# A change to a kernel

A Trainium2 kernel in raw Bass. Each change is traced through the code before it is run; then its result is given, and at the end why.

## The inputs

From the reference program:

~~~python
kernel_name = 'mk_recurrent_d1_jaxref_r4_c70a21'
~~~

The reference program's inputs, by name, type and shape:

~~~text
L0_attn_x: float32 [4, 1024, 256]
L0_attn_W_q: float32 [256, 256]
L0_attn_W_k: float32 [256, 256]
L0_attn_W_v: float32 [256, 256]
L0_attn_W_o: float32 [256, 256]
L0_ffn_wqkv: float32 [2, 256, 1536]
L0_ffn_q_scale: float32 [2, 64]
L0_ffn_k_scale: float32 [2, 64]
L0_ffn_wo: float32 [2, 512, 256]
L0_ffn_ln_g: float32 [2, 256]
L0_ffn_ln_b: float32 [2, 256]
L0_ffn_w1: float32 [2, 256, 1364]
L0_ffn_b1: float32 [2, 1364]
L0_ffn_w2: float32 [2, 682, 256]
L0_ffn_b2: float32 [2, 256]
~~~

## The kernel

This version passes the check below. Parts that the changes do not touch are left out, as marked.

~~~python
import numpy as np
import concourse.bass as bass
from concourse import mybir
from contextlib import ExitStack
F32 = mybir.dt.float32
F32R = mybir.dt.float32r
BF16 = mybir.dt.bfloat16
ALU = mybir.AluOpType
ACT = mybir.ActivationFunctionType
AX = mybir.AxisListType
P = 128
D = 256
KD = D // P
BATCH, SEQ = 4, 1024
TOK = BATCH * SEQ
TILES = TOK // P
TPB = SEQ // P
SUP = 4
SUPERS = TILES // SUP
ST_ROWS = BATCH * (SEQ + 1)
CH, CD = 16, 16
GH = 4
CG = CH // GH
CS = CD ** -0.5
VW = 32
PAIRS = [(0, 0), (0, 1), (0, 2), (1, 0), (1, 1), (2, 0)]
SHIFT_ROW = len(PAIRS) * CD
SROWS = SHIFT_ROW + 2
SLOTS = 3
LOADS = 2 * len(PAIRS) + 1
LAYERS = 2
LH, LD = 8, 64
INNER = LH * LD
KI = INNER // P
HID = 682
HC = 6
QK_SCALE = 8.0
NEG = -1e30
WHOLE = HID // P
# ... lines 40 to 42 left out
ONE = 1
# ... lines 44 to 52 left out
    qs, ks, vin, _, _ = K.stacks
# ... lines 54 to 61 left out
        sb = lambda n, s, d: c.enter_context(nc.sbuf_tensor(n, s, d))
        ps = lambda n, s, d: c.enter_context(nc.psum_tensor(n, s, d))
        mine = []
        def sem(name):
            mine.append(c.enter_context(nc.semaphore(name)))
            return mine[-1]
        wst = sb("p1_wst", [P, KD, 768], F32)
        whi = sb("p1_whi", [P, KD, 768], F32R)
        wlo = sb("p1_wlo", [P, KD, 768], F32R)
# ... lines 71 to 76 left out
        thi = sb("p1_thi", [P, 2, KD, SUP * P], F32R)
        tlo = sb("p1_tlo", [P, 2, KD, SUP * P], F32R)
# ... lines 79 to 81 left out
        pT = ps("p1_pT", [P, KD, 512], F32)
        pQ = ps("p1_pQ", [P, 4, 512], F32)
        pV = ps("p1_pV", [P, 2, 2, D], F32)
        w_loaded, w_hi, w_split, masked = sem("p1_w_loaded"), sem("p1_w_hi"), sem("p1_w_split"), sem("p1_masked")
        x_loaded = [sem(f"p1_x_loaded{i}") for i in range(2)]
# ... lines 87 to 90 left out
        t_ready, t_hi, t_lo = sem("p1_t_ready"), sem("p1_t_hi"), sem("p1_t_lo")
# ... lines 92 to 98 left out
        block = c.enter_context(nc.Block())
        def steps(e, first, step):
            first()
            with e.Fori(0, SUPERS // 2 - 1) as it:
                for j in range(2):
                    step(it * 2 + j, j, it, False)
            step(SUPERS - 2, 0, SUPERS // 2 - 1, False)
            step(SUPERS - 1, 1, SUPERS // 2 - 1, True)
# ... lines 107 to 132 left out
            def step(s, j, it, final):
                store_xn(s, j, it)
                if not final and not (isinstance(s, int) and s >= SUPERS - 2):
                    sp.dma_start(xin[:, j], x_t[s + 2]).then_inc(x_loaded[j], 16)
                rest_of(s, j, it)
# ... lines 138 to 153 left out
            def step(s, j, it, final):
                if not final:
                    rstd_of(s + 1, 1 - j)
                for g in range(CG):
                    pool.wait_ge(part1, ONE + s * CG + g + 1)
                    pool.tensor_tensor(parts[:, g, 2], rest[:, g], parts[:, g, 1],
                                       ALU.subtract).then_inc(part2, 1)
# ... lines 161 to 177 left out
        def _(act):
            act.wait_ge(w_loaded, ONE + 32)
            act.activation(whi[:, :, :], wst[:, :, :], ACT.Copy).then_inc(w_hi, 1)
            def hi_of(s, j):
                act.wait_ge(t_ready, ONE + s + 1)
                act.activation(thi[:, j], pT[:, :, :], ACT.Copy).then_inc(t_hi, 1)
            def step(s, j, it, final):
                for g in range(CG):
                    u = s * CG + g
                    act.wait_ge(q_ready, ONE + u + 1)
                    act.wait_ge(part_stored[g], ONE + s * 16)
                    act.activation(parts[:, g, 0], pQ[:, g], ACT.Copy).then_inc(part0, 1)
                    act.wait_ge(rest_ready, ONE + CG + u + 1)
                    act.activation(parts[:, g, 1], rest[:, g], ACT.Copy).then_inc(part1, 1)
                    if g == CG - 2 and not final:
                        hi_of(s + 1, 1 - j)
            steps(act, lambda: hi_of(0, 0), step)
# ... lines 195 to 214 left out
            def lo_of(s, j):
                dve.wait_ge(t_hi, ONE + s + 1)
                dve.tensor_tensor(tlo[:, j], pT[:, :, :], thi[:, j].bitcast(F32), ALU.subtract).then_inc(t_lo, 1)
# ... lines 218 to 318 left out
        sb = lambda n, s, d: c.enter_context(nc.sbuf_tensor(n, s, d))
        ps = lambda n, s, d: c.enter_context(nc.psum_tensor(n, s, d))
        mine = []
        def sem(name):
            mine.append(c.enter_context(nc.semaphore(name)))
            return mine[-1]
# ... lines 325 to 337 left out
        pO = ps("ca_pO", [P, 512], F32)
# ... lines 339 to 347 left out
        block = c.enter_context(nc.Block())
# ... lines 349 to 374 left out
            def step(n, u, it, started, more):
                for i, k in enumerate(DIAGONAL):
                    if i == SPREAD_AT and more:
                        spread(u + 1, it)
                    for pair in range(2):
                        p = pr[:, k % 2, pair, :, 0:P]
                        pool.wait_ge(p_ready, ONE + 2 + n * 2 * NSTEP + 2 * k + pair + 1)
                        pool.sem_inc(K.passed, 1)
                        pool.affine_select(out=p, in_=p, compare_op=ALU.is_ge, fill=0.0, base=0,
                                           pattern=[[0, 2], [1, P]], channel_multiplier=-1).then_inc(cut, 1)
# ... lines 385 to 403 left out
            def step(n, u, it, started, more):
                at, _ = plan(started, more)
                if n and n - 1 + SLOTS < ITERS:
                    sp.wait_ge(s_ready, ONE + n * 2 * NSTEP)
                    load(n - 1 + SLOTS, (u - 1) % SLOTS)
                for job, kind, half in sum(at, []):
                    if kind == "out":
                        store(n - half, half, n * RJ + job + 1)
                    elif kind == "shift":
                        place_shift((u + 1) % SLOTS, n * RJ + job + 1)
# ... lines 414 to 511 left out
            def step(n, u, it, started, more):
                for k in range(NSTEP):
                    q0, w = span(k)
                    for pair in range(2):
                        act.wait_ge(s_ready, ONE + n * 2 * NSTEP + 2 * k + pair + 1)
                        act.wait_ge(pv_done, ONE + n * NSTEP + max(k - 1, 0))
                        act.activation(pr[:, k % 2, pair, :, 0:w], pS[:, pair, :, 0:w], ACT.Exp,
                                       scale=CS).then_inc(p_ready, 1)
                    if k == 0 and started:
                        copy_out(n - 1, 1)
                    if k == TPB // 2:
                        copy_out(n, 0)
# ... lines 524 to 591 left out
def load_h(sp, F, layer, X, s, j):
    r0 = (2 * layer + 1) * ST_ROWS + s * SUP * P + s * SUP // TPB + 1
    for cols, first in ((slice(0, P), r0), (slice(P, D), r0 - 1)):
        sp.dma_start(F.hh[:, j, :, cols], X[bass.ds(first, SUP * P), cols].rearrange("(n p) d -> p n d", p=P))\
          .then_inc(F.sems["h_loaded"][j], 16)
def score_place(h):
    return 2 * (h // 4) + h % 2, h // 2 % 2
def phase_window(nc, K, W, F, layer, X, wqkv, wo, qk_scales, w1):
    NW = TILES
# ... lines 601 to 603 left out
    base, masks = K.base, K.masks
    S = W.sems
    g0 = layer * NW
    def steps(e, step):
        with e.Fori(0, NW // 4 - 1) as it:
            for j in range(4):
                step(it * 4 + j, j, it)
        for j in range(4):
            step(NW - 4 + j, j, NW // 4 - 1)
# ... lines 613 to 621 left out
    with nc.Block() as block:
# ... lines 623 to 653 left out
            def step(w, j, it):
                if isinstance(w, int) and w == NW - 4:
                    start_feed()
                sp.wait_ge(S["x1_ready"], ONE + 2 + g0 + w + 1)
                sp.dma_start(X[bass.ds(stage_row(2 * layer + 1, w), P), :], x1[:, j % 2])\
                  .then_inc(S["x1_stored"][j % 2], 16)
                nxt = ahead(w, j, it, 4)
                if nxt:
                    load(*nxt)
# ... lines 663 to 667 left out
        def _(pool):
# ... lines 669 to 679 left out
            def add(w, j, it):
# ... lines 681 to 701 left out
            def step(w, j, it):
                nxt = ahead(w, j, it, 2)
                if nxt:
                    pool.wait_ge(S["pn_ready"], ONE + 2 * (g0 + w) + 2)
                rope(nxt)
            steps(pool, step)
        @block.scalar
        def _(act):
            act.dma_start(scales[:, :, :], qk_scales[layer][None].broadcast_to([P, 4, LD])).then_inc(S["w_loaded"], 16)
            act.dma_start(wo_st[:, :, :], wo[layer].rearrange("(k p) n -> p k n", p=P)).then_inc(S["w_loaded"], 16)
            def turned(w, j, it):
# ... lines 713 to 721 left out
            def exps(w, j, it, hf):
                act.wait_ge(S["max_ready"], ONE + 2 * (g0 + w) + hf + 1)
                for h in range(4 * hf, 4 * hf + 4):
                    bank, slot = score_place(h)
# ... lines 726 to 790 left out
        def _(dve):
            def split(i, lo, st, hi):
                dve.wait_ge(S["w_hi"], ONE + 4 * layer + i + 1)
                dve.tensor_tensor(lo, st, hi.bitcast(F32), ALU.subtract).then_inc(S["w_split"], 1)
            def lo_of(w, j, it):
                dve.wait_ge(S["t_hi"], ONE + g0 + w + 1)
                dve.tensor_tensor(tlo[:, j % 2], pX[:, 3, 0:D].rearrange("p (k t) -> p k t", k=KD),
                                  thi[:, j % 2].bitcast(F32), ALU.subtract).then_inc(S["t_lo"], 1)
# ... lines 799 to 884 left out
        def _(pe):
# ... lines 886 to 891 left out
            def project(w, j, it):
                pe.wait_ge(S["t_lo"], ONE + g0 + w + 1)
                for z in range(3):
# ... lines 895 to 908 left out
                    terms = [(t, m, k) for k in range(KD) for t, m in ((thi, qkv_hi), (thi, qkv_lo), (tlo, qkv_hi))]
# ... lines 910 to 933 left out
            def attend(w, j, it):
                last = min(w + 3, NW) if isinstance(w, int) else w + 3
# ... lines 936 to 955 left out
            def turn_k(w, j, it):
                last = min(w + 2, NW) if isinstance(w, int) else w + 2
# ... lines 958 to 963 left out
            def turn_q(w, j, it):
                last = min(w + 2, NW) if isinstance(w, int) else w + 2
# ... lines 966 to 969 left out
            def output(w, j, it):
                pe.wait_ge(S["ot_hi"], ONE + g0 + w + 1)
                terms = [(oth, m, k) for k in range(KI) for m in (wo_hi, wo_lo)] + [(otl, wo_hi, k) for k in range(KI)]
# ... lines 973 to 978 left out
            def score(w, j, it, hf):
# ... lines 980 to 984 left out
                for c in (2 * hf, 2 * hf + 1):
                    for r in range(2):
                        rows = slice(r * LD, (r + 1) * LD)
                        bank, slot = score_place(2 * c + r)
# ... lines 989 to 1001 left out
            pe.wait_ge(S["w_split"], ONE + 4 * layer + 4)
            pe.sem_inc(K.passed, 1)
            def step(w, j, it):
                a1, a2, a3 = (ahead(w, j, it, n) for n in (1, 2, 3))
                if a2:
                    project(*a2)
                attend(w, j, it)
                if a3:
                    turn_h(*a3)
                if a1:
                    score(*a1, 0)
# ... lines 1013 to 1019 stand in the diff
    (w2_st, w2_hi, w2_lo, b1a, b1g, lng, lnb, b2t, hh, xr, stt, mv, ve, rstd, hn, hf, thi, tlo, gl, af,
     ahi, alo, xb, x2, pT, pH, pO) = F.tensors
# ... lines 1022 to 1037 stand in the diff
        half = slice(3 * P * part, (3, WHOLE)[part] * P)
        return w[:, :, 0:TAIL_COL].rearrange("p k (z c) -> p k z c", z=2)[:, :, :, half]
    with nc.Block() as block:
        @block.sync
        def _(sp):
            def load(dst, src, columns=False, sem="w_loaded"):
                sp.dma_start(dst, src, allow_slow_non_contiguous=columns).then_inc(S[sem], 16)
            def row(stage, s):
                return stage * ST_ROWS + s * N + s * SUP // TPB + 1
            load(lng[:, :], ln_g[layer].rearrange("(k p) -> p k", p=P), True, sem="ln_loaded")
            load(lnb[:, :], ln_b[layer].rearrange("(k p) -> p k", p=P), True, sem="ln_loaded")
# ... lines 1049 to 1059 left out
            def load_x(s, j):
                sp.dma_start(xr[:, j], X[bass.ds(row(2 * layer + 1, s), N), :].rearrange("(n p) d -> p n d", p=P))\
                  .then_inc(S["x_loaded"][j], 16)
            def store(s, j):
                sp.wait_ge(S["x2_ready"], ONE + 2 + SUP * (g0 + s + 1))
                sp.dma_start(X[bass.ds(row(2 * layer + 2, s), N), :].rearrange("(n p) d -> p n d", p=P), x2[:, j])\
                  .then_inc(S["x2_stored"][j], 16)
            load_x(0, 0)
# ... lines 1068 to 1073 stand in the diff
                    load_h(sp, F, layer, X, s + 2, j)
                store(s - 1, 1 - j)
                if within(s, 1) is not None:
                    sp.wait_ge(S["xb_ready"], ONE + g0 + s)
                    load_x(s + 1, 1 - j)
            steps(sp, step)
            for j in range(2):
                sp.wait_ge(S["x2_stored"][j], ONE + (layer + 1) * (NS // 2) * 16)
            sp.sem_inc(K.passed, 1)
        @block.gpsimd
        def _(pool):
# ... lines 1085 to 1096 left out
            def low(s, j, ch):
                u = (g0 + s) * HC + ch
                pool.wait_ge(S["a_hi"], ONE + u + 1)
                pool.tensor_tensor(alo[:, j, ch], af[:, ch % 2], ahi[:, j, ch].bitcast(F32), ALU.subtract)\
                    .then_inc(S["a_lo"], 1)
            rstd_of(0, 0)
            rstd_of(1, 1)
            def body(s, j, it):
                for ch in range(WHOLE):
                    low(s, j, ch)
                    if ch == 1 and within(s, 2) is not None:
                        rstd_of(s + 2, j)
            body(0, 0, 0)
# ... lines 1110 to 1119 stand in the diff
            for part in range(3):
                act.activation(chunks_of(w1_hi, part), chunks_of(w1_st, part), ACT.Copy).then_inc(S["w_hi"], 1)
            def turned(s, j):
                act.wait_ge(S["t_ready"], ONE + g0 + s + 1)
                act.wait_ge(S["t_lo"], ONE + g0 + s)
                for k in range(KD):
                    ins = act.activation(hf[:, k], pT[:, k], ACT.Identity, bias=lnb[:, k:k + 1], scale=lng[:, k:k + 1])
                    ins.then_inc(S["hf_ready"], 1)
                act.wait_ge(S["hf_ready"], ONE + KD * (g0 + s + 1))
                act.activation(thi[:, j], hf[:, :, :], ACT.Copy).then_inc(S["t_hi"], 1)
            def gelus(s, j, midway=lambda: None):
                for ch in range(HC):
                    if ch == HC // 2:
                        midway()
                    u = (g0 + s) * HC + ch
                    act.wait_ge(S["g_ready"], ONE + u + 1)
                    act.wait_ge(S["act_ready"], ONE + u + 1)
                    rows = slice(0, P) if ch < WHOLE else slice(GATE_ROW, GATE_ROW + TAIL)
                    act.activation(gl[rows, ch % 2], pH[rows, ch % 2, 1], ACT.Gelu, bias=b1g[rows, ch:ch + 1])\
# ... lines 1139 to 1144 stand in the diff
            act.activation(w2_hi[:, :, :], w2_st[:, :, :], ACT.Copy).then_inc(S["w_hi"], 1)
            gelus(0, 0, lambda: turned(1, 1))
            def step(s, j, it):
                if within(s, 1) is not None:
# ... lines 1149 to 1155 stand in the diff
                dve.wait_ge(S["h_loaded"][j], ONE + (layer * (NS // 2) + it + 1) * 32)
                for n in range(SUP):
                    dve.bn_stats(stt[:, j, n], hh[:, j, n]).then_inc(S["stats"], 1)
                dve.wait_ge(S["stats"], ONE + (g0 + s) * SUP + SUP)
                dve.sem_inc(K.passed, 1)
# ... lines 1161 to 1168 left out
            def lo_of(s, j):
                dve.wait_ge(S["t_hi"], ONE + g0 + s + 1)
                dve.tensor_tensor(tlo[:, j], hf[:, :, :], thi[:, j].bitcast(F32), ALU.subtract).then_inc(S["t_lo"], 1)
            def gated(s, j, ch):
# ... lines 1173 to 1175 left out
                if ch < WHOLE:
                    dve.scalar_tensor_tensor(af[:, ch % 2], pH[:, ch % 2, 0], b1a[:, ch:ch + 1], gl[:, ch % 2],
                                             ALU.add, ALU.mult).then_inc(S["act_ready"], 1)
                else:
                    rows = slice(GATE_ROW, GATE_ROW + TAIL)
                    for row0 in (0, GATE_ROW):
                        ins = dve.scalar_tensor_tensor(af[row0:row0 + TAIL, ch % 2], pH[0:TAIL, ch % 2, 1],
                                                       b1a[rows, ch:ch + 1], gl[rows, ch % 2], ALU.add, ALU.mult)
                    ins.then_inc(S["act_ready"], 1)
            def tail_low(s, j):
                u = (g0 + s) * HC + WHOLE
                rows = slice(GATE_ROW, GATE_ROW + TAIL)
# ... lines 1188 to 1201 stand in the diff
                    if within(s, 2) is not None:
                        if ch == 2:
# ... lines 1204 to 1209 stand in the diff
                dve.wait_ge(S["w_hi"], ONE + 4 * layer + part + 1)
                dve.tensor_tensor(chunks_of(w1_lo, part), chunks_of(w1_st, part), chunks_of(w1_hi, part).bitcast(F32),
                                  ALU.subtract).then_inc(S["w_split"], 1)
# ... lines 1213 to 1218 left out
            dve.wait_ge(S["w_hi"], ONE + 4 * layer + 4)
            dve.tensor_tensor(w2_lo[:, :, :], w2_st[:, :, :], w2_hi[:, :, :].bitcast(F32), ALU.subtract)\
               .then_inc(S["w_split"], 1)
# ... lines 1222 to 1228 left out
            tail_low(0, 0)
            def step(s, j, it):
                if within(s, 1) is not None:
# ... lines 1232 to 1237 stand in the diff
        def _(pe):
# ... lines 1239 to 1244 stand in the diff
                ins.then_inc(S["t_ready"], 1)
            def up(s, j, midway=lambda: None):
                pe.wait_ge(S["t_lo"], ONE + g0 + s + 1)
                for ch in range(HC):
# ... lines 1249 to 1251 left out
                    pe.wait_ge(S["act_ready"], ONE + u + 1)
                    for half in range(2) if ch < WHOLE else (1,):
                        col = half * HA + ch * P if ch < WHOLE else TAIL_COL
                        cols = slice(col, col + P)
                        terms = [(m, t, k) for k in range(KD) for m, t in ((w1_hi, thi), (w1_hi, tlo), (w1_lo, thi))]
                        for i, (m, t, k) in enumerate(terms):
# ... lines 1258 to 1265 stand in the diff
                    ts = slice(n * P, (n + 1) * P)
                    terms = [(t, m, ch) for ch in range(WHOLE) for t, m in ((ahi, w2_hi), (ahi, w2_lo), (alo, w2_hi))]
                    terms += [(ahi, w2_hi, WHOLE), (ahi, w2_lo, WHOLE)]
                    for i, (t, m, ch) in enumerate(terms):
# ... lines 1270 to 1275 stand in the diff
                pe.wait_ge(S["w_split"], ONE + 4 * layer + 3)
                turn(1, 1)
            up(0, 0, midway)
            pe.wait_ge(S["w_split"], ONE + 4 * layer + 4)
            pe.sem_inc(K.passed, 1)
            def step(s, j, it):
# ... lines 1282 to 1420 stand in the diff
    sems.update({n: [c.enter_context(nc.semaphore(f"{prefix}{n}{i}")) for i in range(k)] for n, k in rings.items()})
    return sems
def start_at_one(e, sems):
    for s in sems:
        for x in (s if isinstance(s, list) else [s]):
            e.sem_inc(x, ONE)
# ... lines 1427 to 1434 stand in the diff
        sb("xt", [P, 4, D], F32), sb("hs", [P, 4, P], F32),
        sb("thi", [P, 2, KD, P], F32R), sb("tlo", [P, 2, KD, P], F32R),
        sb("qk", [P, 2, 2 * INNER], F32), sb("sq", [P, 2 * INNER], F32),
# ... lines 1438 to 1440 left out
        sb("v", [P, 4, INNER], F32), sb("kt", [P, KI, 2, P], F32), sb("qt", [P, KI, P], F32),
        sb("sm", [P, LH, 2 * P], F32), sb("nmax", [P, LH], F32), sb("sums", [P, LH], F32), sb("rsum", [P, LH], F32),
        sb("pe", [P, LH, 2 * P], F32), sb("pn", [P, LH, 2 * P], F32), sb("pt", [P, 4, 512], F32),
# ... lines 1444 to 1451 stand in the diff
        sb("b1a", [P, HC], F32), sb("b1g", [P, HC], F32), sb("lng", [P, KD], F32), sb("lnb", [P, KD], F32),
        sb("b2t", [P, D], F32), F.hh, sb("xr", [P, 2, SUP, D], F32),
        sb("stt", [P, 2, SUP, 6], F32), sb("mv", [P, 2, SUP, 2], F32), sb("ve", [P, 2, SUP], F32),
        sb("rstd", [P, 2, SUP], F32), sb("hn", [P, 2, SUP, D], F32), sb("hf", [P, KD, N], F32),
        sb("thi", [P, 2, KD, N], F32R), sb("tlo", [P, 2, KD, N], F32R), sb("gl", [P, 2, N], F32),
# ... lines 1457 to 1462 stand in the diff
        X = nc.dram_tensor("X", [(2 * LAYERS + 1) * ST_ROWS, D], F32, kind="Internal").ap()
        QKP = nc.dram_tensor("QKP", [BATCH * CG, P, 3, SEQ], BF16, kind="Internal").ap()
        VA = nc.dram_tensor("VA", [BATCH, CG, P, TPB, GH * CD], F32, kind="Internal").ap()
        AO = nc.dram_tensor("AO", [TOK, D], F32, kind="Internal").ap()
        K = Named()
        K.passed = c.enter_context(nc.semaphore("passed"))
        K.ident = sb("ident", [P, P], F32)
        K.identb = sb("identb", [P, P], BF16)
        K.mhalf = sb("mhalf", [P, 2 * LH], F32)
        K.zeros = sb("zeros", [(2 * LAYERS + 1) * BATCH, D], F32)
        K.masks = sb("masks", [P, 3, 2 * P], F32)
        K.base = sb("base", [P, TPB, 4, LD], F32)
        WS = semaphores(c, nc, "w_", (
# ... lines 1476 to 1478 left out
            "pt_first", "pt_last", "kt_ready", "kt_copied", "qt_ready", "qt_copied", "ot_ready", "ot_hi", "ot_lo",
            "tc_ready", "qkn_ready", "s_ready", "wo_ready"), {"qkv_loaded": 3, "x_loaded": 4, "x1_stored": 2})
        FS = semaphores(c, nc, "f_", (
# ... lines 1482 to 1488 stand in the diff
        K.zeroed = zeroed = c.enter_context(nc.semaphore("zeroed"))
        with nc.Block() as block:
            @block.gpsimd
            def _(pool):
                pool.memset(K.mhalf[:, :], -0.5)
                pool.memset(K.zeros[:, :], 0.0).then_inc(made, 1)
                pool.wait_ge(made, 1)
                pool.memset(K.ident[:, :], 0.0).then_inc(made, 1)
                pool.memset(K.identb[:, :], 0.0).then_inc(made, 1)
                pool.wait_ge(made, 3)
                for t in (K.ident, K.identb):
                    pool.affine_select(out=t[:, :], in_=t[:, :], compare_op=ALU.not_equal, fill=1.0,
                                       base=0, pattern=[[-1, P]], channel_multiplier=1).then_inc(made, 1)
            @block.sync
            def _(sp):
                sp.dma_start(K.base[:, :, :, :], tables).then_inc(zeroed, 16)
                sp.wait_ge(made, 1)
                sp.dma_start(X.rearrange("(g r) d -> g r d", r=SEQ + 1)[:, 0, :], K.zeros[:, :]).then_inc(zeroed, 16)
        with ExitStack() as c1:
            K.stacks = (c1.enter_context(nc.sbuf_tensor("ca_qs", [SROWS, SLOTS, GH, SEQ], BF16)),
                        c1.enter_context(nc.sbuf_tensor("ca_ks", [SROWS, SLOTS, GH, SEQ], BF16)),
                        c1.enter_context(nc.sbuf_tensor("ca_vin", [P, SLOTS, TPB, GH * CD], F32)),
                        c1.enter_context(nc.sbuf_tensor("ca_va", [P, SLOTS, TPB, GH * VW], F32)),
                        [c1.enter_context(nc.semaphore(f"ca_loaded{i}")) for i in range(SLOTS)])
            phase_project(nc, K, x, X, QKP, VA, wqk, wv)
            phase_causal(nc, K, QKP, VA, AO)
        with ExitStack() as c2:
            sb2 = lambda n, s, d: c2.enter_context(nc.sbuf_tensor(n, s, d))
# ... lines 1517 to 1532 stand in the diff
    inv = (f(1) / f(10000) ** (half / f(LD))).astype(f)
    t = np.arange(SEQ, dtype=f)
    freqs = t[:, None] * inv[None, :]
    base = ((half + f(0.4 * LD)) / f(1.4 * LD)).astype(f)
# ... lines 1537 to 1565 left out
~~~

## The check

Each version is built for the chip and then run in the instruction-level simulator with its race detector on. The run must end, and the outputs must be finite and agree with the reference within bounds. A version can fail by a data race, a semaphore race, a deadlock, NaN or inf, wrong values, a read of memory that it has not written, or a refusal by the build. The simulator fills memory that was never written with NaN and refuses most reads of bytes that still belong to an earlier tile. The race detector takes semaphore waits and drains, with what follows from them, as order. Queue order serves between TensorE's matmuls and transposes, except in the row-tile case below; on another engine it does not order a compute instruction's write after an earlier compute instruction's read, whatever the distance. It also counts as data races, when nothing orders them, two engines on one PSUM bank and 32-partition quadrant, reads included; two matmuls from different row tiles of one tiling mode into one bank and quadrant; and two Pool instructions in which different Q7 cores both read or both write the same 16 partitions, the cores being counted from each operand's start partition. A wait on an engine's compute instruction covers its earlier compute instructions. Most reads of SBUF or PSUM bytes last written under another tensor's name are refused, padding included.

## Change 1, to the kernel above

~~~diff
--- before.py
+++ after.py
@@ -1013,7 +1013,7 @@
                     score(*a1, 1)
                 output(w, j, it)
             steps(pe, step)
-def phase_feed(nc, K, W, F, layer, X, ln_g, ln_b, b1, w2, b2):
+def phase_feed(nc, K, W, F, layer, X, ln_g, ln_b, b1, w2, b2, AO, x, woc, out):
     NS = SUPERS
     N = SUP * P
     HA = WHOLE * P
@@ -1022,16 +1022,26 @@
     w1_st, w1_hi, w1_lo = W.weights
     S = F.sems
     g0 = layer * NS
+    closing = layer == LAYERS - 1
+    O = F.closing
+    L = NS - 1
+    a = [w1_st[:, j, 0:SUP * D].rearrange("p (n d) -> p n d", n=SUP) for j in range(2)]
+    by_tile = lambda t, n: t[:, n // 2, n % 2 * D:(n % 2 + 1) * D]
+    gate = [w1_st[:, :, SUP * D:SUP * D + N], gl]
+    spare = K.base[:, :, :, :].rearrange("p t f d -> p (t f d)").rearrange("p (z n d) -> p z n d", z=2, n=SUP)
+    xi = [spare[:, 0], hh[:, 1]]
+    prod = [spare[:, 1], af]
+    wo_st = w2_st[:, 0:KD]
+    res = [w2_st[:, KD:KD + SUP], xr[:, 0]]
+    last = lambda s: int(s == L)
+    a_hi = lambda s: [thi[:, 0, k] if s == L else alo[:, k, HC - 1] for k in range(KD)]
+    a_lo = lambda s: [tlo[:, 0, k] if s == L else O.lo[:, k] for k in range(KD)]
+    tiles = lambda d: d.rearrange("(s n p) d -> s p n d", n=SUP, p=P)
     def steps(e, step):
-        with e.Fori(0, NS // 2 - 2) as it:
-            step(it * 2 + 1, 1, it)
-            step(it * 2 + 2, 0, it + 1)
-        step(NS - 3, 1, NS // 2 - 2)
-        step(NS - 2, 0, NS // 2 - 1)
-        step(NS - 1, 1, NS // 2 - 1)
-        step(NS, 0, NS // 2)
+        for s in range(1, NS + 1):
+            step(s, s % 2, s // 2)
     def within(s, n):
-        return None if isinstance(s, int) and s + n >= NS else s + n
+        return None if s + n >= NS else s + n
     def chunks_of(w, part):
         if part == 2:
             return w[:, :, TAIL_COL:TAIL_COL + P]
@@ -1068,6 +1078,42 @@
             load_x(1, 1)
             sp.wait_ge(S["hn_ready"], ONE + g0 + 1)
             load_h(sp, F, layer, X, 2, 0)
+            def load_a(s):
+                sp.dma_start(a[s % 2], tiles(AO)[s]).then_inc(O.a_loaded[s % 2], 16)
+            def load_xi(s):
+                sp.dma_start(xi[last(s)], tiles(x)[s]).then_inc(O.xi_loaded, 16)
+            def finished(s):
+                sp.wait_ge(O.res_ready, ONE + s + 1)
+                sp.dma_start(tiles(out)[s], res[0]).then_inc(O.stored, 16)
+                if s + 1 < L:
+                    load_xi(s + 1)
+            def closing_step(s, j, it):
+                if within(s, 2) is not None:
+                    sp.wait_ge(S["hn_ready"], ONE + g0 + s + 1)
+                    load_h(sp, F, layer, X, s + 2, j)
+                if within(s, 1) is not None:
+                    sp.wait_ge(S["xb_ready"], ONE + g0 + s)
+                    load_x(s + 1, 1 - j)
+                if s >= 3:
+                    finished(s - 3)
+                if s >= 2 and s < NS:
+                    sp.wait_ge(O.turned, ONE + s - 2 + 1)
+                    load_a(s)
+            if closing:
+                sp.wait_ge(S["w_split"], ONE + 4 * layer + 4)
+                sp.dma_start(wo_st, woc.rearrange("(k p) n -> p k n", p=P)).then_inc(O.wo_loaded, 16)
+                load_a(0)
+                load_a(1)
+                load_xi(0)
+                steps(sp, closing_step)
+                sp.wait_ge(S["hn_ready"], ONE + g0 + NS)
+                load_xi(L)
+                finished(L - 1)
+                for n in range(SUP):
+                    sp.wait_ge(O.res_ready, ONE + L + n + 1)
+                    sp.dma_start(tiles(out)[L][:, n], res[1][:, n]).then_inc(O.stored, 16)
+                sp.wait_ge(O.stored, ONE + (L + SUP) * 16)
+                return
             def step(s, j, it):
                 if within(s, 2) is not None:
                     sp.wait_ge(S["hn_ready"], ONE + g0 + s + 1)
@@ -1110,10 +1156,19 @@
             def step(s, j, it):
                 if within(s, 0) is not None:
                     body(s, j, it)
+            def gated_sum(s):
+                pool.wait_ge(O.xi_loaded, ONE + (s + 1) * 16)
+                pool.wait_ge(O.prod_ready, ONE + (s + 1) * SUP)
+                pool.wait_ge(O.stored, ONE + s * 16)
+                pool.tensor_tensor(res[0], prod[0], xi[0], ALU.add).then_inc(O.res_ready, 1)
             def whole(s, j, it):
                 add_b2(s - 1, 1 - j, it - 1 + j)
+                if closing and s >= 3:
+                    gated_sum(s - 3)
                 step(s, j, it)
             steps(pool, whole)
+            if closing:
+                gated_sum(L - 1)
         @block.scalar
         def _(act):
             act.wait_ge(S["w1_loaded"], ONE + (layer + 1) * 4 * 16)
@@ -1139,6 +1194,18 @@
                        .then_inc(S["gelu_done"], 1)
                     act.wait_ge(S["act_ready"], ONE + 2 + u + 1)
                     act.activation(ahi[:, j, ch], af[:, ch % 2], ACT.Copy).then_inc(S["a_hi"], 1)
+                    if closing and ch == HC // 2 and s >= 2:
+                        attended(s - 2)
+            def attended(s):
+                act.wait_ge(O.turned, ONE + s + 1)
+                for k in range(KD):
+                    ins = act.activation(a_hi(s)[k], pT[:, k], ACT.Copy)
+                ins.then_inc(O.hi, 1)
+            def silus(s):
+                act.wait_ge(S["x2_ready"], ONE + 2 + SUP * (g0 + s + 1))
+                act.wait_ge(O.prod_ready, ONE + s * SUP)
+                act.activation(gate[0], x2[:, s % 2].rearrange("p (k n) d -> p k (n d)", k=KD), ACT.Silu)\
+                   .then_inc(O.gate_ready, 1)
             act.wait_ge(S["ln_loaded"], ONE + (layer + 1) * 2 * 16)
             turned(0, 0)
             act.wait_ge(S["w_loaded"], ONE + (layer + 1) * 8 * 16)
@@ -1149,7 +1216,19 @@
                     turned(s + 1, 1 - j)
                 if within(s, 0) is not None:
                     gelus(s, j)
+                if closing and s == 1:
+                    act.wait_ge(O.wo_loaded, ONE + 16)
+                    act.activation(O.wo_hi[:, :, :], wo_st, ACT.Copy).then_inc(O.wo_split, 1)
+                if closing and s == NS:
+                    attended(s - 2)
+                    attended(L)
+                if closing and s >= 2:
+                    silus(s - 2)
             steps(act, step)
+            if closing:
+                for n in range(SUP):
+                    act.wait_ge(S["x2_ready"], ONE + 2 + SUP * (g0 + L) + n + 1)
+                    act.activation(by_tile(gate[1], n), x2[:, L % 2, n], ACT.Silu).then_inc(O.gate_ready, 1)
         @block.vector
         def _(dve):
             def moments(s, j, it):
@@ -1188,14 +1267,50 @@
                 dve.wait_ge(S["a_hi"], ONE + u + 1)
                 dve.tensor_tensor(ahi[rows, j, WHOLE], af[rows, WHOLE % 2], ahi[rows, j, WHOLE].bitcast(F32),
                                   ALU.subtract).then_inc(S["tail_lo"], 1)
+            def attended_lo(s):
+                dve.wait_ge(O.hi, ONE + s + 1)
+                for k in range(KD):
+                    ins = dve.tensor_tensor(a_lo(s)[k], pT[:, k], a_hi(s)[k].bitcast(F32), ALU.subtract)
+                ins.then_inc(O.lo_ready, 1)
+            def gated_output(s, n):
+                if n == 0:
+                    dve.wait_ge(O.gate_ready, ONE + s + 1)
+                    dve.wait_ge(O.res_ready, ONE + s)
+                dve.wait_ge(O.ao_ready, ONE + s * SUP + n + 1)
+                dve.tensor_tensor(prod[0][:, n], pO[:, n % 2, D:2 * D], by_tile(gate[0], n), ALU.mult)\
+                   .then_inc(O.prod_ready, 1)
+            def closing_tile(n):
+                dve.wait_ge(O.gate_ready, ONE + L + n + 1)
+                dve.wait_ge(O.ao_ready, ONE + L * SUP + n + 1)
+                dve.tensor_tensor(by_tile(prod[1], n), pH[:, n // 2, n % 2, 0:D], by_tile(gate[1], n), ALU.mult)\
+                   .then_inc(O.prod_ready, 1)
+                dve.wait_ge(O.prod_ready, ONE + L * SUP + n + 1)
+                if n == 0:
+                    dve.wait_ge(O.xi_loaded, ONE + NS * 16)
+                    dve.wait_ge(O.res_ready, ONE + L)
+                dve.tensor_tensor(res[1][:, n], by_tile(prod[1], n), xi[1][:, n], ALU.add).then_inc(O.res_ready, 1)
             def residual(s, j, it):
                 dve.wait_ge(S["xb_ready"], ONE + g0 + s + 1)
-                dve.wait_ge(S["x2_stored"][j], ONE + (layer * (NS // 2) + it) * 16)
+                if closing:
+                    dve.wait_ge(O.gate_ready, ONE + max(s - 1, 0))
+                else:
+                    dve.wait_ge(S["x2_stored"][j], ONE + (layer * (NS // 2) + it) * 16)
                 for n in range(SUP):
                     if n == SUP - 1 and within(s, 1) is not None:
                         tail_low(s + 1, 1 - j)
+                    if closing and s == L and n == SUP - 1:
+                        gated_output(s - 1, n)
+                        closing_tile(0)
+                        closing_tile(1)
                     dve.wait_ge(S["o_ready"], ONE + (g0 + s) * SUP + n + 1)
+                    if closing and s >= 1 and (s < L or n < SUP - 1):
+                        dve.wait_ge(O.ao_ready, ONE + (s - 1) * SUP + n + 1)
                     dve.tensor_tensor(x2[:, j, n], pO[:, n % 2, 0:D], xb[:, j, n], ALU.add).then_inc(S["x2_ready"], 1)
+                    if closing and s >= 1 and (s < L or n < SUP - 1):
+                        gated_output(s - 1, n)
+                if closing and s == L:
+                    closing_tile(2)
+                    closing_tile(3)
             def body(s, j, it):
                 for ch in range(HC):
                     gated(s, j, ch)
@@ -1204,6 +1319,8 @@
                             moments(s + 2, j, it + 1)
                         elif ch == 3:
                             normalise(s + 2, j, it + 1)
+                    if closing and ch == WHOLE - 1 and s >= 2:
+                        attended_lo(s - 2)
             moments(0, 0, 0)
             normalise(0, 0, 0)
             for part in range(3):
@@ -1232,6 +1349,13 @@
                     lo_of(s + 1, 1 - j)
                 if within(s, 0) is not None:
                     body(s, j, it)
+                if closing and s == 1:
+                    dve.wait_ge(O.wo_split, ONE + 1)
+                    dve.tensor_tensor(O.wo_lo[:, :, :], wo_st, O.wo_hi[:, :, :].bitcast(F32), ALU.subtract)\
+                       .then_inc(O.wo_split, 1)
+                if closing and s == NS:
+                    attended_lo(s - 2)
+                    attended_lo(L)
                 residual(s - 1, 1 - j, it - 1 + j)
             steps(dve, step)
         @block.tensor
@@ -1239,6 +1363,8 @@
             def turn(s, j):
                 pe.wait_ge(S["hn_ready"], ONE + g0 + s + 1)
                 pe.wait_ge(S["hf_ready"], ONE + KD * (g0 + s))
+                if closing and s >= 4:
+                    pe.wait_ge(O.lo_ready, ONE + s - 3)
                 for k in range(KD):
                     for n in range(SUP):
                         ins = pe.transpose(pT[:, k, n * P:(n + 1) * P], hn[:, j, n, k * P:(k + 1) * P], K.ident[:, :])
@@ -1258,8 +1384,39 @@
                             ins = pe.matmul(pH[:, ch % 2, half], m[:, k, cols], t[:, j, k], start=i == 0,
                                             stop=i == len(terms) - 1)
                     ins.then_inc(S["g_ready"], 1)
+            def turn_a(s):
+                pe.wait_ge(O.a_loaded[s % 2], ONE + (s // 2 + 1) * 16)
+                pe.wait_ge(S["hf_ready"], ONE + KD * (g0 + min(s + 4, NS)))
+                pe.wait_ge(O.lo_ready, ONE + s)
+                for k in range(KD):
+                    for n in range(SUP):
+                        ins = pe.transpose(pT[:, k, n * P:(n + 1) * P], a[s % 2][:, n, k * P:(k + 1) * P], K.ident[:, :])
+                ins.then_inc(O.turned, 1)
+            def attend(s, n):
+                pe.wait_ge(O.lo_ready, ONE + s + 1)
+                if s == L:
+                    pe.wait_ge(S["act_ready"], ONE + 2 + (g0 + NS) * HC)
+                    bank = pH[:, n // 2, n % 2, 0:D]
+                else:
+                    pe.wait_ge(O.prod_ready, ONE + max(s * SUP + n - 1, 0))
+                    bank = pO[:, n % 2, D:2 * D]
+                ts = slice(n * P, (n + 1) * P)
+                hi, lo = a_hi(s), a_lo(s)
+                terms = [(t[k], m, k) for k in range(KD) for t, m in ((hi, O.wo_hi), (hi, O.wo_lo), (lo, O.wo_hi))]
+                for i, (t, m, k) in enumerate(terms):
+                    ins = pe.matmul(bank, t[:, ts], m[:, k], start=i == 0, stop=i == len(terms) - 1)
+                ins.then_inc(O.ao_ready, 1)
             def down(s, j):
                 for n in range(SUP):
+                    if closing and s == L and n == 1:
+                        turn_a(L)
+                    if closing and s == L and n == SUP - 1:
+                        attend(s - 1, n)
+                        for i in range(SUP):
+                            attend(L, i)
+                        pe.wait_ge(O.prod_ready, ONE + L * SUP)
+                    elif closing and s >= 1:
+                        pe.wait_ge(O.prod_ready, ONE + max((s - 1) * SUP + n - 1, 0))
                     pe.wait_ge(S["a_lo"], ONE + (g0 + s) * WHOLE + WHOLE)
                     pe.wait_ge(S["tail_lo"], ONE + g0 + s + 1)
                     pe.wait_ge(S["x2_ready"], ONE + (g0 + s) * SUP + n + 1)
@@ -1270,6 +1427,10 @@
                         ins = pe.matmul(pO[:, n % 2, 0:D], t[:, j, ch, ts], m[:, ch], start=i == 0,
                                         stop=i == len(terms) - 1)
                     ins.then_inc(S["o_ready"], 1)
+                    if closing and s == 1 and n == 0:
+                        pe.wait_ge(O.wo_split, ONE + 2)
+                    if closing and s >= 1 and (s < L or n < SUP - 1):
+                        attend(s - 1, n)
             turn(0, 0)
             pe.wait_ge(S["w_split"], ONE + 4 * layer + 1)
             def midway():
@@ -1282,139 +1443,10 @@
                 if within(s, 1) is not None:
                     turn(s + 1, 1 - j)
                 if within(s, 0) is not None:
-                    up(s, j)
+                    up(s, j, lambda: turn_a(s - 2) if closing and s >= 2 else None)
+                elif closing:
+                    turn_a(s - 2)
                 down(s - 1, 1 - j)
-            steps(pe, step)
-def phase_output(nc, K, AO, X, x, wo, out):
-    with ExitStack() as c:
-        sb = lambda n, s, d: c.enter_context(nc.sbuf_tensor(n, s, d))
-        ps = lambda n, s, d: c.enter_context(nc.psum_tensor(n, s, d))
-        mine = []
-        def sem(name):
-            mine.append(c.enter_context(nc.semaphore(name)))
-            return mine[-1]
-        wst = sb("p3_wst", [P, KD, D], F32)
-        whi = sb("p3_whi", [P, KD, D], F32R)
-        wlo = sb("p3_wlo", [P, KD, D], F32R)
-        a = sb("p3_a", [P, 2, SUP, D], F32)
-        f = sb("p3_f", [P, 2, SUP, D], F32)
-        xi = sb("p3_x", [P, 2, SUP, D], F32)
-        thi = sb("p3_thi", [P, 2, KD, SUP * P], F32R)
-        tlo = sb("p3_tlo", [P, 2, KD, SUP * P], F32R)
-        gate = sb("p3_gate", [P, 2, SUP, D], F32)
-        prod = sb("p3_prod", [P, 2, SUP, D], F32)
-        res = sb("p3_res", [P, 2, SUP, D], F32)
-        pT = ps("p3_pT", [P, KD, 512], F32)
-        pO = ps("p3_pO", [P, 2, 2, D], F32)
-        w_loaded, w_hi, w_split = sem("p3_w_loaded"), sem("p3_w_hi"), sem("p3_w_split")
-        a_loaded = [sem(f"p3_a_loaded{i}") for i in range(2)]
-        f_loaded = [sem(f"p3_f_loaded{i}") for i in range(2)]
-        x_loaded = [sem(f"p3_x_loaded{i}") for i in range(2)]
-        stored = [sem(f"p3_stored{i}") for i in range(2)]
-        t_ready, t_hi, t_lo = sem("p3_t_ready"), sem("p3_t_hi"), sem("p3_t_lo")
-        o_ready, prod_ready, gate_ready, res_ready = (
-            sem("p3_o_ready"), sem("p3_prod_ready"), sem("p3_gate_ready"), sem("p3_res_ready"))
-        tiles = lambda d: d.rearrange("(s n p) d -> s p n d", n=SUP, p=P)
-        block = c.enter_context(nc.Block())
-        def steps(e, step):
-            with e.Fori(0, SUPERS // 2 - 1) as it:
-                for j in range(2):
-                    step(it * 2 + j, j, it, True)
-            step(SUPERS - 2, 0, SUPERS // 2 - 1, True)
-            step(SUPERS - 1, 1, SUPERS // 2 - 1, False)
-        @block.sync
-        def _(sp):
-            def load_a(s, j):
-                sp.dma_start(a[:, j], tiles(AO)[s]).then_inc(a_loaded[j], 16)
-            def load_f(s, j):
-                r0 = 2 * LAYERS * ST_ROWS + s * SUP * P + s // 2 + 1
-                sp.dma_start(f[:, j], X[bass.ds(r0, SUP * P), :].rearrange("(n p) d -> p n d", p=P))\
-                  .then_inc(f_loaded[j], 16)
-            def load_x(s, j):
-                sp.dma_start(xi[:, j], tiles(x)[s]).then_inc(x_loaded[j], 16)
-            load_a(0, 0)
-            sp.dma_start(wst[:, :, :], wo.rearrange("(k p) n -> p k n", p=P)).then_inc(w_loaded, 16)
-            load_a(1, 1)
-            for s in range(2):
-                load_f(s, s)
-                load_x(s, s)
-            def step(s, j, it, more):
-                ahead = not (isinstance(s, int) and s + 2 >= SUPERS)
-                if ahead:
-                    sp.wait_ge(t_ready, ONE + s + 1)
-                    load_a(s + 2, j)
-                    sp.wait_ge(gate_ready, ONE + s + 1)
-                    load_f(s + 2, j)
-                sp.wait_ge(res_ready, ONE + s + 1)
-                sp.dma_start(tiles(out)[s], res[:, j]).then_inc(stored[j], 16)
-                if ahead:
-                    load_x(s + 2, j)
-            steps(sp, step)
-            for j in range(2):
-                sp.wait_ge(stored[j], ONE + 16 * SUPERS // 2)
-        @block.scalar
-        def _(act):
-            act.wait_ge(w_loaded, ONE + 16)
-            act.activation(whi[:, :, :], wst[:, :, :], ACT.Copy).then_inc(w_hi, 1)
-            def hi_of(s, j):
-                act.wait_ge(t_ready, ONE + s + 1)
-                act.activation(thi[:, j], pT[:, :, :], ACT.Copy).then_inc(t_hi, 1)
-            hi_of(0, 0)
-            def step(s, j, it, more):
-                if more:
-                    hi_of(s + 1, 1 - j)
-                act.wait_ge(f_loaded[j], ONE + (it + 1) * 16)
-                act.wait_ge(prod_ready, ONE + 2 * s)
-                act.activation(gate[:, j], f[:, j], ACT.Silu).then_inc(gate_ready, 1)
-            steps(act, step)
-        @block.vector
-        def _(dve):
-            start_at_one(dve, mine)
-            dve.wait_ge(w_hi, ONE + 1)
-            dve.tensor_tensor(wlo[:, :, :], wst[:, :, :], whi[:, :, :].bitcast(F32), ALU.subtract).then_inc(w_split, 1)
-            def lo_of(s, j):
-                dve.wait_ge(t_hi, ONE + s + 1)
-                dve.tensor_tensor(tlo[:, j], pT[:, :, :], thi[:, j].bitcast(F32), ALU.subtract).then_inc(t_lo, 1)
-            lo_of(0, 0)
-            dve.sem_inc(prod_ready, 2)
-            def step(s, j, it, more):
-                if more:
-                    lo_of(s + 1, 1 - j)
-                dve.wait_ge(gate_ready, ONE + s + 1)
-                for v in range(2):
-                    dve.wait_ge(o_ready, ONE + 2 * s + v + 1)
-                    dve.tensor_tensor(prod[:, j, 2 * v:2 * v + 2], pO[:, v], gate[:, j, 2 * v:2 * v + 2],
-                                      ALU.mult).then_inc(prod_ready, 1)
-                dve.wait_ge(prod_ready, ONE + 2 + 2 * s + 2)
-                dve.wait_ge(stored[j], ONE + it * 16)
-                dve.wait_ge(x_loaded[j], ONE + (it + 1) * 16)
-                dve.tensor_tensor(res[:, j], prod[:, j], xi[:, j], ALU.add).then_inc(res_ready, 1)
-            steps(dve, step)
-        @block.tensor
-        def _(pe):
-            def turn(s, j, it):
-                pe.wait_ge(a_loaded[j], ONE + (it + 1) * 16)
-                pe.wait_ge(t_lo, ONE + s)
-                for k in range(KD):
-                    for n in range(SUP):
-                        ins = pe.transpose(pT[:, k, n * P:(n + 1) * P], a[:, j, n, k * P:(k + 1) * P], K.ident[:, :])
-                ins.then_inc(t_ready, 1)
-            turn(0, 0, 0)
-            pe.wait_ge(w_split, ONE + 1)
-            def step(s, j, it, more):
-                pe.wait_ge(t_lo, ONE + s + 1)
-                for n in range(SUP):
-                    v, o = n // 2, n % 2
-                    if n == 1 and more:
-                        turn(s + 1, 1 - j, it + j)
-                    if o == 0:
-                        pe.wait_ge(prod_ready, ONE + 2 * s + v + 1)
-                    ts = slice(n * P, (n + 1) * P)
-                    terms = [(t, w, k) for k in range(KD) for t, w in ((thi, whi), (thi, wlo), (tlo, whi))]
-                    for i, (t, w, k) in enumerate(terms):
-                        ins = pe.matmul(pO[:, v, o], t[:, j, k, ts], w[:, k], start=i == 0, stop=i == len(terms) - 1)
-                    if o == 1:
-                        ins.then_inc(o_ready, 1)
             steps(pe, step)
 def semaphores(c, nc, prefix, names, rings):
     sems = {n: c.enter_context(nc.semaphore(prefix + n)) for n in names}
@@ -1427,8 +1459,8 @@
 class Named:
     pass
 def window_tensors(nc, c, W):
-    sb = lambda n, s, d: c.enter_context(nc.sbuf_tensor("w_" + n, s, d))
-    ps = lambda n, s, d: c.enter_context(nc.psum_tensor("w_" + n, s, d))
+    sb = lambda n, s, d: c.enter_context(nc.sbuf_tensor(W.name + n, s, d))
+    ps = lambda n, s, d: c.enter_context(nc.psum_tensor(W.name + n, s, d))
     W.tensors = (
         sb("wo_st", [P, KI, D], F32), sb("wo_hi", [P, KI, D], F32R), sb("wo_lo", [P, KI, D], F32R),
         sb("scales", [P, 4, LD], F32), sb("tab", [P, TPB, 4, LD], F32),
@@ -1444,8 +1476,8 @@
         sb("oth", [P, INNER], F32R), sb("otl", [P, INNER], F32R), sb("x1", [P, 2, D], F32),
         ps("pX", [P, 4, 512], F32), ps("pS", [P, 4, 2, 2 * P], F32))
 def feed_tensors(nc, c, F):
-    sb = lambda n, s, d: c.enter_context(nc.sbuf_tensor("f_" + n, s, d))
-    ps = lambda n, s, d: c.enter_context(nc.psum_tensor("f_" + n, s, d))
+    sb = lambda n, s, d: c.enter_context(nc.sbuf_tensor(F.name + n, s, d))
+    ps = lambda n, s, d: c.enter_context(nc.psum_tensor(F.name + n, s, d))
     N = SUP * P
     F.tensors = (
         sb("w2_st", [P, HC, D], F32), sb("w2_hi", [P, HC, D], F32R), sb("w2_lo", [P, HC, D], F32R),
@@ -1457,6 +1489,9 @@
         sb("af", [P, 2, N], F32), sb("ahi", [P, 2, HC, N], F32R), sb("alo", [P, 2, HC, N], F32R),
         sb("xb", [P, 2, SUP, D], F32), sb("x2", [P, 2, SUP, D], F32),
         ps("pT", [P, KD, N], F32), ps("pH", [P, 2, 2, N], F32), ps("pO", [P, 2, 512], F32))
+    O = F.closing
+    O.lo = sb("ao_lo", [P, KD, N], F32R)
+    O.wo_hi, O.wo_lo = sb("woc_hi", [P, KD, D], F32R), sb("woc_lo", [P, KD, D], F32R)
 def program(nc, x, wqk, wv, woc, wqkv, wo, qk_scales, ln_g, ln_b, w1, b1, w2, b2, tables, out):
     with ExitStack() as c:
         sb = lambda n, s, d: c.enter_context(nc.sbuf_tensor(n, s, d))
@@ -1482,7 +1517,15 @@
             "w_loaded", "w1_loaded", "ln_loaded", "w_hi", "w_split", "cleared", "x2_ready", "hn_ready", "xb_ready", "mv_ready", "ve_ready",
             "rstd_ready", "act_ready", "a_hi", "a_lo", "tail_lo", "t_ready", "t_hi", "t_lo", "hf_ready", "g_ready",
             "gelu_done", "stats", "o_ready"), {"h_loaded": 2, "x_loaded": 2, "x2_stored": 2})
+        OS = Named()
+        closing_sems = [c.enter_context(nc.semaphore("o_" + n)) for n in (
+            "xi_loaded", "wo_loaded", "wo_split", "turned", "hi", "lo_ready", "gate_ready", "prod_ready", "ao_ready",
+            "res_ready", "stored", "a_loaded0", "a_loaded1")]
+        (OS.xi_loaded, OS.wo_loaded, OS.wo_split, OS.turned, OS.hi, OS.lo_ready, OS.gate_ready, OS.prod_ready,
+         OS.ao_ready, OS.res_ready, OS.stored) = closing_sems[:-2]
+        OS.a_loaded = closing_sems[-2:]
         K.starts = [(x, ONE) for sems in (WS, FS) for v in sems.values() for x in (v if isinstance(v, list) else [v])]
+        K.starts += [(x, ONE) for x in closing_sems]
         K.starts += [(WS["kt_copied"], 1), (WS["exp_done"], 2), (WS["x1_ready"], 2), (WS["ot_lo"], 2),
                      (WS["qt_copied"], 1), (FS["act_ready"], 2), (FS["x2_ready"], 2)]
         made = c.enter_context(nc.semaphore("made"))
@@ -1517,16 +1560,16 @@
             weights = (sb2("big_st", [P, KD, 2 * HC * P], F32), sb2("big_hi", [P, KD, 2 * HC * P], F32R),
                        sb2("big_lo", [P, KD, 2 * HC * P], F32R))
             W, F = Named(), Named()
-            W.weights, W.sems, F.sems = weights, WS, FS
+            W.weights, W.sems, F.sems, F.closing = weights, WS, FS, OS
             F.hh = sb2("f_hh", [P, 2, SUP, D], F32)
-            with nc.Fori(0, LAYERS) as layer:
+            for layer in range(LAYERS):
+                W.name, F.name = ("w_", "wb_")[layer], ("f_", "fb_")[layer]
                 with ExitStack() as cw:
                     window_tensors(nc, cw, W)
                     phase_window(nc, K, W, F, layer, X, wqkv, wo, qk_scales, w1)
                 with ExitStack() as cf:
                     feed_tensors(nc, cf, F)
-                    phase_feed(nc, K, W, F, layer, X, ln_g, ln_b, b1, w2, b2)
-        phase_output(nc, K, AO, X, x, woc, out)
+                    phase_feed(nc, K, W, F, layer, X, ln_g, ln_b, b1, w2, b2, AO, x, woc, out)
 def rotary_tables():
     f = np.float32
     half = np.arange(0, LD, 2, dtype=f)
~~~

### Trace

1. Hunks in order.
 - `phase_feed` gains AO, x, woc and out, and closing aliases: `a` and `gate[0]` in `w1_st`, `xi[0]`/`prod[0]` in `K.base`, `xi[1]` in `hh[:, 1]`, `prod[1]` in `af`, `gate[1]` in `gl`, `wo_st`/`res[0]` in `w2_st`, `res[1]` in `xr[:, 0]`. `steps` is unrolled.
 - SP: `load_a`, `load_xi`, `finished`, `closing_step`, and the closing tail.
 - Pool: `gated_sum`.
 - ACT: `attended`, `silus`, the wo split and the last Silu.
 - DVE: `attended_lo`, `gated_output`, `closing_tile`, and a changed `residual`.
 - PE: `turn_a` on pT, `attend` on pO columns D:2D or on pH, and waits in `turn` and `down`.
 - `phase_output` is removed. Tensor names become per layer, 8 KiB of SBUF tensors and 13 semaphores are added, and the layer loop becomes Python.

2. Unrolling. The old pairs were (s=1, it=0), (2, 1), (3, 1), up to (8, 4). `s // 2` gives the same. `within` now gets integers only. For s = 8 every `within` is None.

3. Shapes and space. `K.base` has 8*4*64 = 2048 floats = 2*4*256. `w1_st` has 1536 columns per k, so 1024 for `a` and 512 for `gate[0]` fit. Growth is 4096 + 2048 + 2048 bytes, while `phase_output`'s tensors go; the visible feed tensors come to about 192 KiB against about 208 KiB.

4. Are the aliased bytes free? `wo_st` and `a` are loaded after `sp.wait_ge(S["w_split"], ONE + 4 * layer + 4)`, the last reader of both stagings. `low` writes `alo[:, j, ch]` only for ch 0..4, so `alo[:, k, HC - 1]` is unused. `K.base` belongs to the window phase, ended by its Block. Names stay `big_st`, `base`, `f_hh`, and each alias is written before it is read.

5. pT sharing. In step s PE runs `turn(s+1)`, then `turn_a(s-2)` inside `up`. For s=2, `turn_a(0)` waits hf_ready KD*(g0+4), so `turned(3)` has read pT. `turn(4)` in step 3 waits lo_ready ONE+1, which is `attended_lo(0)`. For s=7, `turn_a(5)` takes min(9, 8)=8. At s=8, `turn_a(7)` waits lo_ready ONE+7. ACT and DVE reads are both covered. The place of `midway` in `up` is left out, but at any chunk PE needs act_ready only from two chunks earlier, and ACT stops after chunk 3, so no cycle forms.

6. Overwrites of `a_hi`: `attended(s)` waits `O.turned` of `turn_a(s)`, issued on PE after `attend(s-1, 3)`. A wait on it covers those matmuls. For L the target is `thi[:, 0]`, last read by `up(6)`, also earlier on PE.

7. pO banks. Can PE write bank n%2 while DVE reads it? `down(s, n)` waits prod_ready (s-1)*4+n-1, meaning `gated_output(s-1, n-2)` is done. `residual` waits ao_ready of `attend(s-1, n)` before reading x2's half, so both PE groups have finished. Each group completes before the next `start` in the bank, and the Trainium skill's PSUM page says that flag clears bits, not data. Closed.

8. Tail on PE and DVE. `down(7, 0)`, `attend(6, 0)`, `turn_a(7)`, then n=1 and 2, then `attend(6, 3)` and four `attend(7, i)` into four pH banks after act_ready reaches its final count. PE then waits prod_ready 28, which is `gated_output(6, 3)`, first among DVE's n=3 actions. `closing_tile(0)` needs gate_ready 8, from x2 of tile (7, 0), done. No cycle appears: ACT's `attended(7)` needs only `turn_a(7)`, which precedes every wait on `residual(7)`.

9. gate and prod. `silus(s)` waits prod_ready s*4 before overwriting `gate[0]`. `residual(s)` waits gate_ready s-1, so `silus(s-2)` has read x2. `gated_output(s, 0)` waits res_ready s before overwriting `prod[0]`. These close.

10. `O.stored`. `gated_sum(s)` waits s*16; store s is issued only after `gated_sum(s)`, so one store is in flight at each intermediate wait. Only the final total sees several. Sound.

11. `O.a_loaded` has one semaphore per slot; `load_a(s)` follows `turned` s-1, which follows the previous load of that slot. Sound.

12. `O.xi_loaded` is a single semaphore for both destinations. Can two loads be in flight at an intermediate wait? First trips: `load_xi(0)` alone; `finished(0)` waits res_ready ONE+1, whose `gated_sum(0)` waited xi_loaded ONE+16, then `load_xi(1)`. A middle trip, `finished(3)` then `load_xi(4)`, is the same. Last trip: `closing_step(8)` runs `finished(5)`, which issues `load_xi(6)` (5+1 < 7). With s = NS no `load_a` follows. SP leaves `steps`, does `sp.wait_ge(S["hn_ready"], ONE + g0 + NS)` and issues `load_xi(L)`.

13. Does that hn_ready wait order load 6 before load 7? `normalise(7)` runs in `body(5)`, on DVE step 5, well before SP reaches this line, and does not depend on `load_xi(6)`. Nothing else lies between the two issues. Both DMAs are then in flight on one semaphore at ONE+96.

14. The reader is Pool's `gated_sum(6)`: `pool.wait_ge(O.xi_loaded, ONE + (s + 1) * 16)`, i.e. ONE+112. Sixteen increments meet it, from load 6, load 7 or a mixture. The skill's DMA page says two DMAs in flight must not share a semaphore at an intermediate count, and that completion is not FIFO per issuing engine. Could another Pool wait hold it until load 6 lands? prod_ready 28 and stored 96 come from DVE, PE and earlier stores; none depends on load 6. So nothing closes it: the wait can be met by load 7's increments, and `xi[0]` could be read early. DVE's own wait at NS*16 takes the full total and is sound.

15. Remaining: `res_ready` has two incrementers, but DVE waits L before its first. `wo_split` likewise: DVE waits ACT's one. `res[1]` in `xr[:, 0]` follows xb_ready. `af` as `prod[1]` follows o_ready, hence a_lo.

16. Weighing. The ambiguous wait exists on every schedule, since SP issues loads 6 and 7 back to back. A data race on `xi[0]` is its consequence and ranks after it. No deadlock, bank conflict or space fault was found. The forecast is that the semaphore race on `O.xi_loaded` is reported; the remaining doubt is whether the detector counts two loads from one SP queue as ordered.

Verdict before the run: it fails with a semaphore race (chance of passing: 20 in 100).

### Result

The version failed with a semaphore race.

~~~text
SemaphoreRace: Pool (I-19300) waits for semaphore $179 o_xi_loaded >= 113, which can be met by SP (I-19113) (incremented it to 113) and also by SP (I-19115) (incremented it to 129): on hardware the wait may pass after either.
~~~

## Trying a fix

Steps 12 to 14 found this fault. Pool's 113 is `gated_sum(6)`'s ONE+112; SP I-19113 is `load_xi(6)`, and I-19115 is `load_xi(L)`, reaching 129. The repair must order the last load's increments after load 6's, keeping the single counter.

~~~diff
--- before.py
+++ after.py
@@ -1108,4 +1108,5 @@
                 steps(sp, closing_step)
                 sp.wait_ge(S["hn_ready"], ONE + g0 + NS)
+                sp.wait_ge(O.xi_loaded, ONE + L * 16)
                 load_xi(L)
                 finished(L - 1)
~~~

The new SP wait is for 113, the total of loads 0 to 6, so load 7 starts only after every increment that Pool's last wait counts. Earlier loads already follow the preceding `gated_sum`. SP waits only on transfers it has already issued, so no deadlock cycle arises, and no semaphore or memory is added. The remaining risk is a second fault in the closing tail, such as an alias or PSUM order, that this race hid. Chance of passing: 88 in 100.

The patched version passed the check.

The run confirms that spacing the last load removes the race, with no second fault behind it; the patched version was not run on a chip. It cures the fault. It gives up the overlap of loads 6 and 7, and `finished(L - 1)` now also follows SP's wait. The sentence before the patch that begins "The repair must" is too strict in both halves. The single counter is a choice: a semaphore of its own for `xi[1]`, in `load_xi` and DVE's wait, is another repair. Load 7's increments could also be ordered after Pool's wait, with `load_xi(L)` placed after `finished(L - 1)`.

## Why change 1 failed

The rule is in the Trainium skill's DMA page: each engine posts its own +1, DMAs of one issuer do not complete in FIFO order, and each in-flight slot needs its own semaphore. At an intermediate wait that counts DMA increments, as here, a later increment is safe only if ordered after the wait or after the increments it counted.

Before the change, `phase_output` had `x_loaded` per slot. A chip could let Pool read `xi[0]` while part of it still holds load 5's data (not run).

The trace in hindsight. The forecast was right, and steps 12 to 14 decided it. `prod_ready` 28 and `stored` 96 hold.

The data race on `xi[0]` that step 16 ranked second is the same fault's consequence; the check found none in the patched version.

The result settles step 16's doubt: the increments of one semaphore by two loads in flight from one SP queue are not taken as ordered. Step 5 set aside the unseen place of `midway` in `up`; step 13 relied on `normalise`, whose `hn_ready` increment is in lines left out.

To carry over. When a change sends several DMAs through one counting semaphore, to one buffer or to more, check at each intermediate wait whether the next DMA can be issued before the awaited one has landed, above all where the tail issues an extra load outside the loop's spacing.
